# Layer-norm statistics of both norms moved from the vector engine to accumulating activations on the scalar engine, with the scalar and GpSimd schedules reordered

A Trainium2 kernel in raw Bass, reviewed for correctness before it was run.

## The reference

~~~python
import numpy as np
import jax
import jax.numpy as jnp
def _softmax(x, axis=-1):
    return jax.nn.softmax(x, axis=axis)
def _gelu(x):
    return jax.nn.gelu(x, approximate=True)
def _silu(x):
    return jax.nn.silu(x)
def _sigmoid(x):
    return jax.nn.sigmoid(x)
def _layernorm(x, axis=-1, eps=1e-05):
    m = jnp.mean(x, axis=axis, keepdims=True)
    v = jnp.var(x, axis=axis, keepdims=True)
    return (x - m) / jnp.sqrt(v + eps)
def _scatter_add(tgt, idx, src, axis=0):
    return tgt.at[idx].add(src)
def _segment_sum(src, seg, n):
    return jax.ops.segment_sum(src, seg, n)
kernel_name = 'mk_adaln_d1_jaxref_r8_660649'
def setup_inputs(seed: int=0):
    np.random.seed(seed)
    _w = jnp.asarray
    def _L0_attn_setup():
        import jax, jax.numpy as jnp
        import numpy as np
        B, L, C = (4, 128, 128)
        H = 8
        D = C // H
        MAX_SAMPLES = 32
        HALF_S = MAX_SAMPLES // 2
        S = 2 * HALF_S + 1
        K = 64
        MAX_FREQ = 16.0
        MIN_FREQ = 1.0
        def _silu(v):
            return v * jax.nn.sigmoid(v)
        key = jax.random.key(seed)
        ks = jax.random.split(key, 6)
        x = jax.random.normal(ks[0], (B, L, C), dtype=jnp.float32)
        wave_w = jax.random.normal(ks[1], (2 * H, C), dtype=jnp.float32) * 0.02
        wave_b = jnp.zeros((2 * H,), dtype=jnp.float32)
        kernel_w = jax.random.normal(ks[2], (H * K, C), dtype=jnp.float32) * (0.1 / np.sqrt(C))
        kernel_b = jnp.zeros((H * K,), dtype=jnp.float32)
        out_w = jax.random.normal(ks[3], (C, C), dtype=jnp.float32) * (0.1 / np.sqrt(C))
        return {'x': x, 'wave_w': wave_w, 'wave_b': wave_b, 'kernel_w': kernel_w, 'kernel_b': kernel_b, 'out_w': out_w}
    _L0_attn_in = _L0_attn_setup()
    def _L0_ffn_setup():
        import jax, jax.numpy as jnp
        import numpy as np
        TOP_K = 2
        key = jax.random.key(seed)
        ks = jax.random.split(key, 5)
        B, S, H, E = (2, 128, 128, 8)
        return {'hidden_states': jax.random.normal(ks[0], (B, S, H), dtype=jnp.float32), 'router_w': jax.random.normal(ks[1], (E, H), dtype=jnp.float32) * 0.02, 'router_b': jax.random.normal(ks[2], (E,), dtype=jnp.float32) * 0.02, 'expert_w': jax.random.normal(ks[3], (E, H, H), dtype=jnp.float32) * 0.02, 'expert_b': jax.random.normal(ks[4], (E, H), dtype=jnp.float32) * 0.02}
    _L0_ffn_in = _L0_ffn_setup()
    _L0_c = _w((lambda *s: np.random.randn(*s).astype(np.float32) * 0.05)(16, 128))
    _L0_wmod = _w((lambda *s: np.random.randn(*s).astype(np.float32) * 0.05)(128, 6 * 128) * 128 ** (-0.5))
    _d = {'L0_attn_x': _L0_attn_in['x'], 'L0_attn_wave_w': _L0_attn_in['wave_w'], 'L0_attn_wave_b': _L0_attn_in['wave_b'], 'L0_attn_kernel_w': _L0_attn_in['kernel_w'], 'L0_attn_kernel_b': _L0_attn_in['kernel_b'], 'L0_attn_out_w': _L0_attn_in['out_w'], 'L0_ffn_router_w': _L0_ffn_in['router_w'], 'L0_ffn_router_b': _L0_ffn_in['router_b'], 'L0_ffn_expert_w': _L0_ffn_in['expert_w'], 'L0_ffn_expert_b': _L0_ffn_in['expert_b'], 'L0_c': _L0_c, 'L0_wmod': _L0_wmod}
    _x0 = _d['L0_attn_x']
    _d['L0_attn_x'] = jax.random.normal(jax.random.fold_in(jax.random.key(seed), 1), (16, 256, 128), dtype=_x0.dtype)
    del _x0
    return _d
def reference(L0_attn_x, L0_attn_wave_w, L0_attn_wave_b, L0_attn_kernel_w, L0_attn_kernel_b, L0_attn_out_w, L0_ffn_router_w, L0_ffn_router_b, L0_ffn_expert_w, L0_ffn_expert_b, L0_c, L0_wmod):
    def _L0_attn_ref(x, wave_w, wave_b, kernel_w, kernel_b, out_w):
        import jax, jax.numpy as jnp
        import numpy as np
        B, L, C = (4, 128, 128)
        H = 8
        D = C // H
        MAX_SAMPLES = 32
        HALF_S = MAX_SAMPLES // 2
        S = 2 * HALF_S + 1
        K = 64
        MAX_FREQ = 16.0
        MIN_FREQ = 1.0
        def _silu(v):
            return v * jax.nn.sigmoid(v)
        Bb, Ll, Cc = x.shape
        wave = _silu(x @ wave_w.T + wave_b).reshape(Bb, Ll, 2, H)
        freq = jax.nn.sigmoid(wave[:, :, 0, :]) * (MAX_FREQ - MIN_FREQ) + MIN_FREQ
        phase = jnp.tanh(wave[:, :, 1, :]) * MAX_FREQ
        freq_avg = freq.mean(axis=-1)
        phase_avg = phase.mean(axis=-1)
        kernel = _silu(x @ kernel_w.T + kernel_b).reshape(Bb, Ll, H, K)
        w = kernel[:, :, :, :S]
        s_idx = jnp.arange(S, dtype=x.dtype) - HALF_S
        base = jnp.arange(Ll, dtype=x.dtype)
        pos = base[None, :, None] + s_idx[None, None, :] * freq_avg[:, :, None] + phase_avg[:, :, None]
        pos = jnp.clip(pos, 0.0, Ll - 1.0)
        lo = jnp.floor(pos).astype(jnp.int32)
        hi = jnp.minimum(lo + 1, Ll - 1)
        frac = pos - lo.astype(x.dtype)
        xh = x.reshape(Bb, Ll, H, D)
        b_ix = jnp.arange(Bb)[:, None, None]
        g_lo = xh[b_ix, lo]
        g_hi = xh[b_ix, hi]
        g = g_lo + frac[..., None, None] * (g_hi - g_lo)
        out_h = jnp.einsum('blshd,blhs->blhd', g, w)
        out = out_h.reshape(Bb, Ll, Cc)
        return _silu(out @ out_w.T)
    def _L0_ffn_ref(hidden_states, router_w, router_b, expert_w, expert_b):
        import jax, jax.numpy as jnp
        import numpy as np
        TOP_K = 2
        logits = jnp.einsum('bsh,eh->bse', hidden_states, router_w) + router_b
        routing_weights = jax.nn.softmax(logits, axis=-1)
        _, top_k_indices = jax.lax.top_k(routing_weights, TOP_K)
        E = router_w.shape[0]
        mask = jax.nn.one_hot(top_k_indices, E, dtype=hidden_states.dtype).sum(axis=-2)
        out = jnp.einsum('bse,ehd,bsd->bsh', mask, expert_w, hidden_states)
        out = out + jnp.einsum('bse,eh->bsh', mask, expert_b)
        return out
    x = L0_attn_x
    mod = (_silu(L0_c) @ L0_wmod).reshape(L0_c.shape[0], 6, 1, -1)
    sa, ca, ga, sb, cb, gb = (mod[:, 0], mod[:, 1], mod[:, 2], mod[:, 3], mod[:, 4], mod[:, 5])
    ga = (2 * (ga >= 0) - 1) * jnp.maximum(jnp.abs(ga), 0.25)
    gb = (2 * (gb >= 0) - 1) * jnp.maximum(jnp.abs(gb), 0.25)
    h = _layernorm(x, axis=-1) * (1 + ca) + sa
    x = x + ga * _L0_attn_ref(h, L0_attn_wave_w, L0_attn_wave_b, L0_attn_kernel_w, L0_attn_kernel_b, L0_attn_out_w)
    h = _layernorm(x, axis=-1) * (1 + cb) + sb
    x = x + gb * _L0_ffn_ref(h, L0_ffn_router_w, L0_ffn_router_b, L0_ffn_expert_w, L0_ffn_expert_b)
    return x
_drawn_inputs = setup_inputs
def setup_inputs(seed=0):
    import zlib
    import numpy as np
    out = dict(_drawn_inputs(seed))
    spreads = {'L0_attn_wave_b': (0.0, 0.8), 'L0_attn_kernel_b': (0.0, 0.8)}
    factors = {'L0_attn_wave_w': 8.0,
     'L0_attn_kernel_w': 8.0,
     'L0_attn_out_w': 8.0,
     'L0_ffn_router_b': 2.758,
     'L0_ffn_expert_b': 8.0}
    for name, (base, spread) in spreads.items():
        noise = np.random.default_rng([zlib.crc32(name.encode()), seed]).standard_normal(out[name].shape)
        drawn = base * np.exp(spread * noise) if base else spread * noise
        out[name] = jnp.asarray(drawn.astype(out[name].dtype))
    for name, factor in factors.items():
        out[name] = (out[name] * factor).astype(out[name].dtype)
    return out
~~~

## The kernel before

This version passed the check below.

Parts that the change does not touch are left out, as marked.

~~~python
from contextlib import ExitStack
import numpy as np
import concourse.bass as bass
from concourse import mybir
ALU = mybir.AluOpType
ACT = mybir.ActivationFunctionType
AX = mybir.AxisListType
F32 = mybir.dt.float32
BF16 = mybir.dt.bfloat16
I16 = mybir.dt.int16
P = 128
B, L, C = 16, 256, 128
LT = L // P
H, D = 8, 16
S, HALF = 33, 16
E = 8
EPS = 1e-5
NP = 3
NW = H * S
HG = 3
NG = -(-H // HG)
UNITS = ((0, 1),) + tuple((i, 2) for i in range(1, B - 1, 2)) + ((B - 1, 1),)
NU = len(UNITS)
BT = 2 * LT
BLK = 6
NB = -(-L // BLK)
SHIFT = (20, 28)
STAGES = ((5, 0, 21), (4, 4, 45), (3, 0, 50), (2, 0, 46), (1, 0, 44), (0, 0, 43))
NGRID = 50
WIDE = 64
ROWS = H + 1
RW = ROWS * S
MW = NB * BLK
END = 19
FREQ_MID, FREQ_T = 8.5, 7.5
PHASE = 16.0
ROUND = 12582912.0
def constants():
# ... lines 39 to 50 left out
    c["erow"] = np.broadcast_to(np.arange(NP * E, dtype=np.float32) % E, (P, NP * E)).copy()
    c["pmask"] = (np.arange(NP * E)[:, None] // E == np.arange(NP)[None, :]).astype(np.float32)
    bits = np.repeat(np.array([1 << k for k, _, _ in STAGES], np.int16), NGRID)
    c["bits"] = np.broadcast_to(bits, (P, len(STAGES) * NGRID)).copy()
    return c
PACKS = {
# ... lines 57 to 62 left out
def build(nc, t):
    ctx = ExitStack()
    with ctx:
        def sb(name, shape, dt=F32):
            return ctx.enter_context(nc.sbuf_tensor(name, shape, dt))
        def bank(name):
            return ctx.enter_context(nc.psum_tensor(name, [P, 512], F32))
        def sem(name):
            return ctx.enter_context(nc.semaphore(name))
        packs, at = {}, {}
        for pack, (rows, columns) in PACKS.items():
            if pack == "proj":
                continue
            packs[pack] = sb(pack, [rows, sum(n for _, n in columns)])
            c0 = 0
            for name, n in columns:
# ... lines 79 to 94 left out
        warm = sb("warm", [P, 512], BF16)
        cT = sb("cT", [P, B]); scT = sb("scT", [P, B])
        wmod = sb("wmod", [P, 6 * C])
        modT = sb("modT", [P, 6, B])
        gsT = sb("gsT", [P, B]); gaT = sb("gaT", [P, B])
        gar = sb("gar", [B, C]); gsr = sb("gsr", [B, C]); gaa = sb("gaa", [B, C])
        gab = sb("gab", [P, B, C])
        mhalf = sb("mhalf", [P, BT])
        x = sb("x", [P, B * LT, C])
        st1 = sb("st1", [P, BT, 6]); mv1 = sb("mv1", [P, BT, 2]); ve1 = sb("ve1", [P, BT]); rs1 = sb("rs1", [P, BT])
        mr1 = sb("mr1", [P, BT]); nm1 = sb("nm1", [P, BT])
        xn1 = sb("xn1", [P, BT, C])
        hT = sb("hT", [P, BT * P])
        hs = [sb(f"hs{i}", [P, BT, H, 2 * D]) for i in range(2)]
        T = [sb(f"T{i}", [P, BT, ROWS, WIDE]) for i in range(2)]
        th = sb("th", [P, BT, 2, H]); sums = sb("sums", [P, BT, 2])
        f = sb("f", [P, BT]); lp = sb("lp", [P, BT]); invf = sb("invf", [P, BT]); nlf = sb("nlf", [P, BT])
        u = sb("u", [P, BT, NGRID]); eI = sb("eI", [P, BT, NGRID], I16)
        sc = sb("sc", [P, BT, NB]); sf = sb("sf", [P, BT, NB]); near = sb("near", [P, BT, NB])
        mask = sb("mask", [P, len(STAGES), BT, NGRID], I16)
        lps = sb("lps", [P, BT, 2]); lpe = sb("lpe", [P, BT, 2])
        fe = sb("fe", [P, BT, 2 * END]); kap = sb("kap", [P, BT, 2, END])
        prod = sb("prod", [P, BT, 2, H, END]); endw = sb("endw", [P, BT, 2, H])
        c = sb("c", [P, BT, MW])
        AT = sb("AT", [P, BT, H, MW])
        A = [sb(f"A{i}", [P, LT, H, L]) for i in range(2)]
        aoT = sb("aoT", [P, BT * P])
        y = sb("y", [P, BT, C]); yg = sb("yg", [P, BT, C])
        st2 = sb("st2", [P, BT, 6]); mv2 = sb("mv2", [P, BT, 2]); ve2 = sb("ve2", [P, BT]); rs2 = sb("rs2", [P, BT])
        mr2 = sb("mr2", [P, BT]); nm2 = sb("nm2", [P, BT])
        xn2 = sb("xn2", [P, BT, C])
        h2T = sb("h2T", [P, BT * P])
        lg = sb("lg", [P, BT, E]); top = sb("top", [P, BT, E]); topi = sb("topi", [P, BT, E], mybir.dt.uint32)
        hit = sb("hit", [P, BT, 2, NP * E]); mk = sb("mk", [P, BT, NP * E])
        mkT = sb("mkT", [NP * E, BT * P], BF16)
        mkb = [sb(f"mkb{i}", [P, E, BT * P], BF16) for i in range(2)]
        hm = [sb(f"hm{i}", [P, E, L]) for i in range(2)]
        moeT = sb("moeT", [P, BT * P])
        scratch = nc.dram_tensor("mask_rows", (2, E, BT * P), BF16, kind="Internal").ap()
# ... lines 134 to 138 left out
        pL = bank("pL")
        d_c = sem("d_c"); d_wmod = sem("d_wmod"); d_early = sem("d_early"); d_late = sem("d_late"); d_kb = sem("d_kb")
        d_proj = sem("d_proj"); d_bits = sem("d_bits"); d_exp = sem("d_exp")
        d_x = [sem(f"d_x{i}") for i in range(NU)]
        d_gar = sem("d_gar"); d_gab = sem("d_gab")
        d_mk = sem("d_mk"); d_mkb = [sem(f"d_mkb{i}") for i in range(2)]
        d_out = sem("d_out")
        g_zero = sem("g_zero"); v_zero = sem("v_zero")
        v_kbp = sem("v_kbp"); v_ebp = sem("v_ebp"); v_modT = sem("v_modT"); v_gar = sem("v_gar")
        a_silc = sem("a_silc"); t_mod = sem("t_mod")
        v_bs1 = sem("v_bs1"); v_mv1 = sem("v_mv1"); g_ve1 = sem("g_ve1"); g_rs1 = sem("g_rs1"); a_xn1 = sem("a_xn1")
        v_bs2 = sem("v_bs2"); v_mv2 = sem("v_mv2"); g_ve2 = sem("g_ve2"); g_rs2 = sem("g_rs2"); a_xn2 = sem("a_xn2")
        g_mr1 = sem("g_mr1"); g_nm1 = sem("g_nm1"); g_mr2 = sem("g_mr2"); g_nm2 = sem("g_nm2")
        t_xT = sem("t_xT"); a_hT = sem("a_hT"); t_hb = sem("t_hb"); a_hs = sem("a_hs")
        t_row = sem("t_row"); a_row = sem("a_row"); a_th = sem("a_th")
        v_sum = sem("v_sum"); v_fp = sem("v_fp"); v_inv = sem("v_inv"); v_lin = sem("v_lin"); a_u = sem("a_u")
        v_sR = sem("v_sR"); v_eI = sem("v_eI"); v_sc = sem("v_sc"); v_sf = sem("v_sf"); v_near = sem("v_near")
        v_mask = sem("v_mask"); v_lps = sem("v_lps"); v_lpe = sem("v_lpe"); v_pe = sem("v_pe"); v_kap = sem("v_kap")
        g_v = sem("g_v"); a_abs = sem("a_abs"); a_c = sem("a_c"); g_prod = sem("g_prod")
        v_net = sem("v_net"); v_mult = sem("v_mult"); v_end = sem("v_end"); v_endw = sem("v_endw")
        t_A = sem("t_A"); a_A = sem("a_A"); t_ao = sem("t_ao"); a_ao = sem("a_ao"); t_y = sem("t_y"); a_y = sem("a_y")
        g_yg = sem("g_yg"); g_x2 = sem("g_x2")
        t_x2T = sem("t_x2T"); a_h2T = sem("a_h2T"); t_lg = sem("t_lg"); v_lg = sem("v_lg")
        v_top = sem("v_top"); v_topi = sem("v_topi"); v_hit = sem("v_hit"); v_mk = sem("v_mk")
        t_mk = sem("t_mk"); a_mk = sem("a_mk"); t_mb = sem("t_mb"); v_hm = sem("v_hm")
        t_moe = sem("t_moe"); a_moe = sem("a_moe"); t_out = sem("t_out"); v_out = sem("v_out")
        block = ctx.enter_context(nc.Block())
        N_ZERO = 6
        LAST = NU - 1
# ... lines 168 to 177 left out
        def tiles(n):
            return LT * UNITS[n][1]
        def of_x(n):
            return x[:, LT * before(n):LT * before(n) + tiles(n), :]
        def rows_of(name, n):
            i0, ni = UNITS[n]
            return t[name][i0:i0 + ni].rearrange("b (t p) c -> p (b t) c", p=P)
        def moe_bank(n):
            return pY if n == LAST else pE
        def scale_of(k, n, b):
            return modT[:, k, before(n) + b:before(n) + b + 1]
        def start_of(n, bt, rows, s0, s1):
            c0 = SHIFT[bt % LT]
            return T[n % 2][:, bt, rows, c0 + s0:c0 + s1]
        @block.sync
        def _(sp):
            def load_x(n):
                sp.dma_start(of_x(n), rows_of("x", n)).then_inc(d_x[n], 16)
            load_x(0)
            sp.dma_start(packs["early"][:, :], t["early"]).then_inc(d_early, 16)
            sp.dma_start(bits[:, :, :], t["bits"].rearrange("p (k j) -> p k j", j=NGRID)).then_inc(d_bits, 16)
            load_x(1)
            sp.dma_start(packs["experts"][:, :], t["experts"]).then_inc(d_exp, 16)
# ... lines 201 to 208 left out
            def masks(n):
                if n == LAST:
                    return
                w = tiles(n) * P
# ... lines 213 to 220 left out
            def store(n):
                sp.wait_ge(v_out, n + 1)
                sp.dma_start(rows_of("out", n), of_x(n)).then_inc(d_out, 16)
            for i in range(-2, NU + 2):
                run(i, -1, masks)
                run(i, -2, store)
            sp.wait_ge(d_out, 16 * NU)
        @block.gpsimd
        def _(pool):
            nc.gpsimd.memset(mhalf[:, :], -0.5).then_inc(g_zero, 1)
            nc.gpsimd.memset(proj[:, NW + 2 * H:RW], 0.0).then_inc(g_zero, 1)
            nc.gpsimd.memset(kbl[:, NW + 2 * H:RW], 0.0).then_inc(g_zero, 1)
            for i in range(2):
                nc.gpsimd.memset(hs[i][:, :, :, :], 0.0).then_inc(g_zero, 1)
            nc.gpsimd.memset(T[1][:, :, :, :], 0.0).then_inc(g_zero, 1)
            pool.wait_ge(g_zero, 1)
            def rstd(n, ready, mv, ve, done, rs, out, mr, half, nm, last):
                w = tiles(n)
                pool.wait_ge(ready, n + 1)
                nc.gpsimd.tensor_scalar(ve[:, 0:w], mv[:, 0:w, 1], EPS, None, ALU.add).then_inc(done, 1)
                pool.wait_ge(done, n + 1)
                nc.gpsimd.tensor_tensor(rs[:, 0:w], ve[:, 0:w], mhalf[:, 0:w], ALU.pow).then_inc(out, 1)
                pool.wait_ge(out, n + 1)
                nc.gpsimd.tensor_tensor(mr[:, 0:w], mv[:, 0:w, 0], rs[:, 0:w], ALU.mult).then_inc(half, 1)
                pool.wait_ge(half, n + 1)
                nc.gpsimd.tensor_scalar(nm[:, 0:w], mr[:, 0:w], -1.0, None, ALU.mult).then_inc(last, 1)
            def rstd1(n):
                if n > 0:
                    pool.wait_ge(a_xn1, n)
                rstd(n, v_mv1, mv1, ve1, g_ve1, rs1, g_rs1, mr1, g_mr1, nm1, g_nm1)
            def rstd2(n):
                if n > 0:
                    pool.wait_ge(a_xn2, n)
                rstd(n, v_mv2, mv2, ve2, g_ve2, rs2, g_rs2, mr2, g_mr2, nm2, g_nm2)
            def products(n):
                pool.wait_ge(v_kap, n + 1)
                pool.wait_ge(a_row, LT * before(n + 1))
                if n > 0:
                    pool.wait_ge(v_endw, n)
                for q in range(LT):
                    for side in range(2):
                        s0 = side * (S - END)
                        own = slice(q, tiles(n), LT)
                        c0 = SHIFT[q] + s0
                        ins = nc.gpsimd.tensor_tensor(
                            prod[:, own, side, :, :], T[n % 2][:, own, 0:H, c0:c0 + END],
                            spread(kap[:, own, side, :], [P, UNITS[n][1], H, END], 2), ALU.mult)
                ins.then_inc(g_prod, 1)
            def distance(n):
                w = tiles(n)
                pool.wait_ge(v_near, n + 1)
                if n > 0:
                    pool.wait_ge(v_mult, LT * before(n))
                nc.gpsimd.tensor_tensor(
                    c[:, 0:w, :].rearrange("p a (j r) -> p a j r", r=BLK),
                    spread(mrow.rearrange("p (j r) -> p j r", r=BLK), [P, w, NB, BLK], 1),
                    spread(near[:, 0:w, :], [P, w, NB, BLK], 3), ALU.subtract).then_inc(g_v, 1)
            def gated(n):
                i0, ni = UNITS[n]
                w = tiles(n)
                if n == 0:
                    pool.wait_ge(d_gab, 16)
                pool.wait_ge(a_y, n + 1)
                nc.gpsimd.tensor_tensor(
                    yg[:, 0:w, :].rearrange("p (b t) c -> p b t c", t=LT), y[:, 0:w, :].rearrange("p (b t) c -> p b t c", t=LT),
                    spread(gab[:, i0:i0 + ni, :], [P, ni, LT, C], 2), ALU.mult).then_inc(g_yg, 1)
                pool.wait_ge(g_yg, n + 1)
                nc.gpsimd.tensor_tensor(of_x(n), yg[:, 0:w, :], of_x(n), ALU.add).then_inc(g_x2, 1)
            for i in range(-2, NU + 2):
                run(i, 2, rstd1)
                run(i, -1, gated)
                run(i, -1, rstd2)
                run(i, 1, products)
                run(i, 1, distance)
        @block.scalar
        def _(act):
            act.dma_start(cT[:, :], t["cT"]).then_inc(d_c, 16)
            act.dma_start(wmod[:, :], t["wmod"]).then_inc(d_wmod, 16)
            act.dma_start(kbl[:, 0:NW], t["kbl"].to_broadcast([NP, NW])).then_inc(d_kb, 16)
            wvb = t["wvb"].rearrange("r a -> a r")
            act.dma_start(kbl[:, NW:NW + H], wvb[:, 0:H].to_broadcast([NP, H])).then_inc(d_kb, 16)
            act.dma_start(kbl[:, NW + H:NW + 2 * H], wvb[:, 32:32 + H].to_broadcast([NP, H])).then_inc(d_kb, 16)
            act.wait_ge(d_c, 16)
            nc.scalar.activation(scT[:, :], cT[:, :], ACT.Silu).then_inc(a_silc, 1)
            act.dma_start(proj[:, 0:NW], t["proj"][:, 0:NW]).then_inc(d_proj, 16)
            act.dma_start(proj[:, NW:NW + H], t["proj"][:, NW:NW + H]).then_inc(d_proj, 16)
            act.dma_start(proj[:, NW + H:NW + 2 * H], t["proj"][:, NW + 32:NW + 40]).then_inc(d_proj, 16)
            def normal(n, ready, xn, rs, nm, done):
                act.wait_ge(ready, n + 1)
                for bt in range(tiles(n)):
                    ins = nc.scalar.activation(xn[:, bt, :], of_x(n)[:, bt, :], ACT.Identity,
                                               bias=nm[:, bt:bt + 1], scale=rs[:, bt:bt + 1])
                ins.then_inc(done, 1)
            def norm1(n):
                act.wait_ge(d_x[n], 16)
                if n > 0:
                    act.wait_ge(t_xT, n)
                normal(n, g_nm1, xn1, rs1, nm1, a_xn1)
            def norm2(n):
                if n > 0:
                    act.wait_ge(t_x2T, n)
                normal(n, g_nm2, xn2, rs2, nm2, a_xn2)
            def front_hT(n):
                if n == 0:
                    act.wait_ge(v_modT, 2)
                act.wait_ge(t_xT, n + 1)
                if n > 0:
                    act.wait_ge(t_row, LT * before(n))
                    act.wait_ge(t_hb, n)
                for b in range(UNITS[n][1]):
                    nc.scalar.activation(hT[:, b * L:(b + 1) * L], pX[:, b * L:(b + 1) * L], ACT.Identity,
                                         bias=scale_of(0, n, b), scale=scale_of(1, n, b)).then_inc(a_hT, 1)
            def front_row(n):
                for bt in range(tiles(n)):
# ... lines 335 to 341 left out
                    nc.scalar.activation(start_of(n, bt, slice(0, ROWS), 0, S),
                                         pR[g % 2][:, 0:RW].rearrange("p (h s) -> p h s", s=S), ACT.Silu).then_inc(a_row, 1)
            def front_hs(n):
                w = tiles(n)
                act.wait_ge(t_hb, n + 1)
                if n >= 2:
                    act.wait_ge(t_ao, before(n - 1))
                dst = hs[n % 2][:, 0:w, :, :].rearrange("p t (j a) (q d) -> p (t j) (a q) d", a=2, q=2)[:, :, 0:4:3, :]
                nc.scalar.activation(dst, pX[:, 0:w * C].rearrange("p (x a d) -> p x a d", a=2, d=D), ACT.Copy).then_inc(a_hs, 1)
            def front_wave(n):
                act.wait_ge(a_row, LT * before(n + 1))
                if n > 0:
                    act.wait_ge(v_sum, n)
                for q in range(LT):
                    own = slice(q, tiles(n), LT)
                    wave = T[n % 2][:, own, H, SHIFT[q]:SHIFT[q] + 2 * H]
                    nc.scalar.activation(th[:, own, 0, :], wave[:, :, 0:H], ACT.Tanh, scale=0.5)
                    ins = nc.scalar.activation(th[:, own, 1, :], wave[:, :, H:2 * H], ACT.Tanh)
                ins.then_inc(a_th, 1)
            def front_u(n):
# ... lines 362 to 364 left out
                for bt in range(tiles(n)):
                    ins = nc.scalar.activation(u[:, bt, :], xrow, ACT.Identity, bias=nlf[:, bt:bt + 1],
                                               scale=invf[:, bt:bt + 1])
                ins.then_inc(a_u, 1)
            def front_c(n):
# ... lines 370 to 372 left out
                act.wait_ge(a_abs, n + 1)
                nc.scalar.activation(c[:, 0:w, :], c[:, 0:w, :], ACT.Relu, bias=1.0, scale=-1.0).then_inc(a_c, 1)
            def mid_A(n, b, halves=(0, 1)):
                img = before(n) + b
                if n > 0:
                    act.wait_ge(t_ao, before(n - 1) + min(b, UNITS[n - 1][1] - 1) + 1)
                for m in halves:
                    for j in range(H // 2):
                        k = 4 * m + j
                        act.wait_ge(t_A, 8 * img + k + 1)
                        nc.scalar.activation(A[b][:, m, 2 * j:2 * j + 2, :].rearrange("p h l -> p (h l)"), pT[k % 2][:, :],
                                             ACT.Copy).then_inc(a_A, 1)
            def mid_ao(n):
                w = tiles(n) * P
                act.wait_ge(t_ao, before(n + 1))
                if n > 0:
                    act.wait_ge(t_y, n)
                nc.scalar.activation(aoT[:, 0:w], pY[:, 0:w], ACT.Copy).then_inc(a_ao, 1)
            def mid_y(n):
                w = tiles(n)
# ... lines 393 to 396 left out
            def back_h2T(n):
                act.wait_ge(t_x2T, n + 1)
                if n > 0:
                    act.wait_ge(v_hm, before(n))
                    act.wait_ge(t_lg, n)
                for b in range(UNITS[n][1]):
                    nc.scalar.activation(h2T[:, b * L:(b + 1) * L], pX[:, b * L:(b + 1) * L], ACT.Identity,
                                         bias=scale_of(3, n, b), scale=scale_of(4, n, b)).then_inc(a_h2T, 1)
            def back_mk(n):
                w = tiles(n) * P
                act.wait_ge(t_mk, n + 1)
                if n > 0:
                    act.wait_ge(t_moe, before(n))
                    act.wait_ge(d_mk, 16 * n)
                nc.scalar.activation(mkT[:, 0:w], pL[0:NP * E, 0:w], ACT.Copy).then_inc(a_mk, 1)
            def back_moe(n):
                if n == 0:
# ... lines 414 to 417 left out
                for b in range(UNITS[n][1]):
                    nc.scalar.activation(moeT[:, b * L:(b + 1) * L], moe_bank(n)[:, b * L:(b + 1) * L], ACT.Copy,
                                         scale=scale_of(5, n, b)).then_inc(a_moe, 1)
            for i in range(-2, NU + 2):
                run(i, 1, front_hT)
                second(i, -1, mid_A, 1)
                run(i, -1, mid_ao)
                run(i, -1, mid_y)
                run(i, 1, front_row)
                run(i, 1, front_wave)
                run(i, 0, front_c)
                run(i, 1, front_hs)
                run(i, 1, front_u)
                run(i, -1, norm2)
                run(i, -1, back_h2T)
                if i > LAST:
                    run(i, -1, back_mk)
                run(i, -2, back_moe)
                run(i, 0, mid_A, 0, (0,))
                if i == LAST:
                    run(i, -1, back_mk)
                run(i, 0, mid_A, 0, (1,))
                if i < LAST:
                    run(i, -1, back_mk)
                run(i, 2, norm1)
        @block.vector
        def _(dve):
            def parts_on_partitions(x_, rest, parts, sums_, out, of_part, done):
                nc.vector.tensor_copy(parts[:, 0, :], x_).then_inc(done, 1)
                dve.wait_ge(done, 1)
                nc.vector.tensor_tensor(rest, x_, parts[:, 0, :], ALU.subtract).then_inc(done, 1)
                dve.wait_ge(done, 2)
                nc.vector.tensor_copy(parts[:, 1, :], rest).then_inc(done, 1)
                dve.wait_ge(done, 3)
                nc.vector.tensor_tensor(parts[:, 2, :], rest, parts[:, 1, :], ALU.subtract).then_inc(done, 1)
                nc.vector.tensor_scalar(sums_[:, 0, :], parts[:, 0, :], of_part[:, 0:1], None, ALU.mult).then_inc(done, 1)
                dve.wait_ge(done, 5)
                nc.vector.scalar_tensor_tensor(sums_[:, 1, :], parts[:, 1, :], of_part[:, 1:2], sums_[:, 0, :],
                                               ALU.mult, ALU.add).then_inc(done, 1)
                dve.wait_ge(done, 6)
                nc.vector.scalar_tensor_tensor(out, parts[:, 2, :], of_part[:, 2:3], sums_[:, 1, :],
                                               ALU.mult, ALU.add).then_inc(done, 1)
            def start():
                nc.vector.memset(warm[:, :], 0.0).then_inc(v_zero, 1)
# ... lines 462 to 472 left out
            def modulation():
# ... lines 474 to 476 left out
                dve.wait_ge(v_modT, 1)
                nc.vector.tensor_scalar(modT[:, 1:5:3, :], modT[:, 1:5:3, :], 1.0, None, ALU.add).then_inc(v_modT, 1)
            def gates():
                nc.vector.tensor_scalar(gsT[:, :], modT[:, 5, :], 0.0, 2.0, ALU.is_ge, ALU.mult)
                nc.vector.scalar_tensor_tensor(gaT[:, :], modT[:, 5, :], -1.0, modT[:, 5, :], ALU.mult, ALU.max).then_inc(v_modT, 1)
                dve.wait_ge(v_gar, 1)
                nc.vector.tensor_scalar(gsr[:, :], gar[:, :], 0.0, 2.0, ALU.is_ge, ALU.mult)
                nc.vector.scalar_tensor_tensor(gaa[:, :], gar[:, :], -1.0, gar[:, :], ALU.mult, ALU.max).then_inc(v_gar, 1)
                dve.wait_ge(v_modT, 3)
                nc.vector.tensor_scalar(gaT[:, :], gaT[:, :], 0.25, None, ALU.max).then_inc(v_modT, 1)
                dve.wait_ge(v_gar, 2)
                nc.vector.tensor_scalar(gaa[:, :], gaa[:, :], 0.25, None, ALU.max).then_inc(v_gar, 1)
                dve.wait_ge(v_modT, 4)
                nc.vector.scalar_tensor_tensor(modT[:, 5, :], gsT[:, :], -1.0, gaT[:, :], ALU.add, ALU.mult).then_inc(v_modT, 1)
                dve.wait_ge(v_gar, 3)
                nc.vector.scalar_tensor_tensor(gar[:, :], gsr[:, :], -1.0, gaa[:, :], ALU.add, ALU.mult).then_inc(v_gar, 1)
            def moments(n, st, bs, mv, done):
                for bt in range(tiles(n)):
                    ins = nc.vector.bn_stats(st[:, bt, :], of_x(n)[:, bt, :])
                ins.then_inc(bs, 1)
                dve.wait_ge(bs, n + 1)
                for bt in range(tiles(n)):
                    ins = nc.vector.bn_aggr(mv[:, bt, :], st[:, bt, :])
                ins.then_inc(done, 1)
            def stats1(n):
                dve.wait_ge(d_x[n], 16)
                if n > 0:
                    dve.wait_ge(g_mr1, n)
                moments(n, st1, v_bs1, mv1, v_mv1)
            def line(n):
                w = tiles(n)
                dve.wait_ge(a_th, n + 1)
                nc.vector.tensor_reduce(sums[:, 0:w, :], th[:, 0:w, :, :], AX.X, ALU.add).then_inc(v_sum, 1)
                dve.wait_ge(v_sum, n + 1)
                nc.vector.tensor_scalar(f[:, 0:w], sums[:, 0:w, 0], FREQ_T / H, FREQ_MID, ALU.mult, ALU.add)
                nc.vector.scalar_tensor_tensor(lp[:, 0:w], sums[:, 0:w, 1], PHASE / H, lcol[:, 0:w], ALU.mult,
                                               ALU.add).then_inc(v_fp, 1)
                dve.wait_ge(v_fp, n + 1)
                nc.vector.reciprocal(invf[:, 0:w], f[:, 0:w]).then_inc(v_inv, 1)
                dve.wait_ge(v_inv, n + 1)
                nc.vector.scalar_tensor_tensor(nlf[:, 0:w], lp[:, 0:w], -1.0, invf[:, 0:w], ALU.mult, ALU.mult).then_inc(v_lin, 1)
            def ends_of(n):
                w = tiles(n)
                nc.vector.tensor_tensor(lps[:, 0:w, :], spread(lp[:, 0:w], [P, w, 2], 2), spread(sign, [P, w, 2], 1),
                                        ALU.mult).then_inc(v_lps, 1)
                nc.vector.tensor_tensor(fe[:, 0:w, :], spread(f[:, 0:w], [P, w, 2 * END], 2),
                                        spread(ends, [P, w, 2 * END], 1), ALU.mult)
                dve.wait_ge(v_lps, n + 1)
                nc.vector.tensor_tensor(lpe[:, 0:w, :], lps[:, 0:w, :], spread(edge, [P, w, 2], 1), ALU.add).then_inc(v_lpe, 1)
                dve.wait_ge(v_lpe, n + 1)
                both = fe[:, 0:w, :].rearrange("p a (e s) -> p a e s", e=2)
                nc.vector.tensor_tensor(both, both,
                                        spread(lpe[:, 0:w, :], [P, w, 2, END], 3), ALU.add).then_inc(v_pe, 1)
                dve.wait_ge(v_pe, n + 1)
                if n > 0:
                    dve.wait_ge(g_prod, n)
                nc.vector.tensor_scalar(kap[:, 0:w, :, :], both, 0.0, 1.0, ALU.max, ALU.min).then_inc(v_kap, 1)
            def grid(n):
                w = tiles(n)
                nk = len(STAGES)
                dve.wait_ge(a_u, n + 1)
                nc.vector.tensor_scalar(u[:, 0:w, :], u[:, 0:w, :], ROUND, None, ALU.add).then_inc(v_sR, 1)
                dve.wait_ge(v_sR, n + 1)
                nc.vector.scalar_tensor_tensor(eI[:, 0:w, :], u[:, 0:w, :], ROUND, jcol[:, 0:w, :], ALU.subtract,
                                               ALU.add).then_inc(v_eI, 1)
                nc.vector.tensor_scalar(sc[:, 0:w, :], u[:, 0:w, 0:NB], ROUND, -float(HALF), ALU.subtract, ALU.max).then_inc(v_sc, 1)
                dve.wait_ge(v_eI, n + 1)
                nc.vector.tensor_tensor(mask[:, :, 0:w, :], spread(eI[:, 0:w, :], [P, nk, w, NGRID], 1),
                                        spread(bits[:, :, :], [P, nk, w, NGRID], 2), ALU.bitwise_and).then_inc(v_mask, 1)
                dve.wait_ge(v_sc, n + 1)
                nc.vector.scalar_tensor_tensor(sf[:, 0:w, :], sc[:, 0:w, :], float(HALF), spread(f[:, 0:w], [P, w, NB], 2),
                                               ALU.min, ALU.mult).then_inc(v_sf, 1)
                dve.wait_ge(v_sf, n + 1)
                if n > 0:
                    dve.wait_ge(g_v, n)
                nc.vector.tensor_tensor(near[:, 0:w, :], sf[:, 0:w, :], spread(lp[:, 0:w], [P, w, NB], 2),
                                        ALU.add).then_inc(v_near, 1)
            def network(n, stages):
                for k in stages:
# ... lines 556 to 561 left out
                    w = tiles(n)
                    rows = T[n % 2][:, 0:w, 0:H, :]
                    nc.vector.copy_predicated(rows[:, :, :, j0:j1],
                                              spread(mask[:, k, 0:w, j0:j1], [P, w, H, j1 - j0], 2),
                                              rows[:, :, :, j0 + (1 << bit):j1 + (1 << bit)]).then_inc(v_net, 1)
            def sum_ends(n):
                w = tiles(n)
                dve.wait_ge(g_prod, n + 1)
                nc.vector.tensor_reduce(endw[:, 0:w, :, :], prod[:, 0:w, :, :, :], AX.X, ALU.add).then_inc(v_endw, 1)
            def spread_out(n, b):
                img = before(n) + b
# ... lines 573 to 577 left out
                for bt in range(2 * b, 2 * b + 2):
                    nc.vector.tensor_tensor(
                        AT[:, bt, :, :].rearrange("p h (j r) -> p h j r", r=BLK),
                        spread(T[n % 2][:, bt, 0:H, 0:NB], [P, H, NB, BLK], 3),
                        spread(c[:, bt, :].rearrange("p (j r) -> p j r", r=BLK), [P, H, NB, BLK], 1),
                        ALU.mult).then_inc(v_mult, 1)
                dve.wait_ge(v_mult, LT * (img + 1))
                dve.wait_ge(v_endw, n + 1)
                own = slice(2 * b, 2 * b + 2)
                nc.vector.tensor_copy(AT[:, own, :, 0:L:L - 1].rearrange("p t h e -> p t e h"),
                                      endw[:, own, :, :]).then_inc(v_end, 1)
            def stats2(n):
                dve.wait_ge(g_x2, n + 1)
                if n > 0:
                    dve.wait_ge(g_mr2, n)
                moments(n, st2, v_bs2, mv2, v_mv2)
            def route(n):
                w = tiles(n)
                if n == 0:
                    dve.wait_ge(d_late, 32)
                dve.wait_ge(t_lg, n + 1)
                nc.vector.tensor_tensor(lg[:, 0:w, :], pL[:, 0:w * E].rearrange("p (a e) -> p a e", e=E),
                                        spread(rb[:, :], [P, w, E], 1), ALU.add).then_inc(v_lg, 1)
                dve.wait_ge(v_lg, n + 1)
                for bt in range(w):
# ... lines 603 to 612 left out
                if n > 0:
                    dve.wait_ge(t_mk, n)
                nc.vector.tensor_tensor(mk[:, 0:w, :], hit[:, 0:w, 0, :], hit[:, 0:w, 1, :], ALU.add).then_inc(v_mk, 1)
            def masked(n, b):
                dve.wait_ge(a_h2T, before(n) + b + 1)
                if n > 0:
                    dve.wait_ge(t_moe, before(n - 1) + min(b, UNITS[n - 1][1] - 1) + 1)
                own = h2T[:, b * L:(b + 1) * L]
                if n == LAST:
                    for k, src in enumerate((pT[0], pT[1], pR[0], pR[1])):
                        dve.wait_ge(t_mb, k + 1)
                        nc.vector.tensor_tensor(hm[b][:, 2 * k:2 * k + 2, :], src[:, :].rearrange("p (e l) -> p e l", e=2),
                                                spread(own, [P, 2, L], 1), ALU.mult).then_inc(v_hm, 1)
                    return
                if b == 0:
                    dve.wait_ge(d_mkb[n % 2], 16 * (n // 2 + 1))
                nc.vector.tensor_tensor(hm[b][:, :, :], mkb[n % 2][:, :, b * L:(b + 1) * L],
                                        spread(own, [P, E, L], 1), ALU.mult).then_inc(v_hm, 1)
            def total(n):
                dve.wait_ge(t_out, n + 1)
                nc.vector.tensor_tensor(of_x(n), moe_bank(n)[:, 0:tiles(n) * C].rearrange("p (a c) -> p a c", c=C),
                                        of_x(n),
                                        ALU.add).then_inc(v_out, 1)
            start()
            for i in range(-2, NU + 2):
                run(i, 0, network, range(0, 2))
                run(i, 2, stats1)
                if i == -2:
                    projection_parts()
                    modulation()
                    gates()
                run(i, 0, sum_ends)
                run(i, -2, masked, 0)
                run(i, 0, network, range(2, 4))
                if i > LAST:
                    run(i, -1, stats2)
                second(i, -2, masked, 1)
                run(i, 0, network, range(4, 6))
                if i <= LAST:
                    run(i, -1, stats2)
                run(i, 1, line)
                run(i, 1, ends_of)
                run(i, 0, spread_out, 0)
                run(i, 1, grid)
                run(i, -1, route)
                second(i, 0, spread_out, 1)
                run(i, -2, total)
                if i == 0:
                    expert_parts()
        @block.tensor
        def _(pe):
# ... lines 664 to 675 left out
            def front_xT(n):
                pe.wait_ge(a_xn1, n + 1)
                if n > 0:
                    pe.wait_ge(a_hs, n)
                if n > 2:
                    pe.wait_ge(a_h2T, before(n - 2))
                for bt in range(tiles(n)):
                    ins = nc.tensor.transpose(pX[:, bt * P:(bt + 1) * P], xn1[:, bt, :], ident)
                ins.then_inc(t_xT, 1)
            def front_row(n):
                for bt in range(tiles(n)):
# ... lines 687 to 739 left out
            def back_x2T(n):
                pe.wait_ge(a_xn2, n + 1)
                pe.wait_ge(a_hs, min(n + 3, NU))
                if n > 0:
                    pe.wait_ge(a_h2T, before(n))
                for bt in range(tiles(n)):
                    ins = nc.tensor.transpose(pX[:, bt * P:(bt + 1) * P], xn2[:, bt, :], ident)
                ins.then_inc(t_x2T, 1)
            def back_logits(n):
                if n == 0:
# ... lines 750 to 821 left out
def kernel(L0_attn_x, L0_attn_wave_w, L0_attn_wave_b, L0_attn_kernel_w, L0_attn_kernel_b, L0_attn_out_w,
# ... lines 823 to 826 left out
    K = L0_attn_kernel_w.shape[0] // H
# ... lines 828 to 842 left out
    arrays["eb"] = a(np.tile(np.asarray(L0_ffn_expert_b), (NP, 1)))
# ... lines 844 to 849 left out
    for name, v in arrays.items():
        v = a(v)
        feed[f"in_{name}"] = v
        t[name] = nc.dram_tensor(f"in_{name}", v.shape, mybir.dt.from_np(v.dtype), kind="ExternalInput").ap()
    t["mod"] = nc.dram_tensor("mod_rows", (B, 6, C), F32, kind="Internal").ap()
    t["weights"] = nc.dram_tensor("weights", (NW, L), F32, kind="Internal").ap()
    t["out"] = nc.dram_tensor("out_0", (B, L, C), F32, kind="ExternalOutput").ap()
# ... lines 857 to 860 left out
~~~

## The change

The change takes the mean and variance of both layer norms off the vector queue. The scalar engine now sums each row with a `Copy` activation and `accum_out`, scales the sum to a negative mean, then sums the centred squares with `Square`. GpSimd turns the sum of squares into the reciprocal deviation and multiplies it by the negative mean to give the bias, which saves one step and two semaphores. `front_hs`, `stats1`, `stats2` and `rstd1` are placed so that the new scalar work fills waiting time.

~~~diff
--- before.py
+++ after.py
@@ -100,10 +100,10 @@
         gar = sb("gar", [B, C]); gsr = sb("gsr", [B, C]); gaa = sb("gaa", [B, C])
         gab = sb("gab", [P, B, C])
         mhalf = sb("mhalf", [P, BT])
         x = sb("x", [P, B * LT, C])
-        st1 = sb("st1", [P, BT, 6]); mv1 = sb("mv1", [P, BT, 2]); ve1 = sb("ve1", [P, BT]); rs1 = sb("rs1", [P, BT])
-        mr1 = sb("mr1", [P, BT]); nm1 = sb("nm1", [P, BT])
+        sum1 = sb("sum1", [P, BT]); sq1 = sb("sq1", [P, BT]); ve1 = sb("ve1", [P, BT]); rs1 = sb("rs1", [P, BT])
+        mu1 = sb("mu1", [P, BT]); nm1 = sb("nm1", [P, BT])
         xn1 = sb("xn1", [P, BT, C])
         hT = sb("hT", [P, BT * P])
         hs = [sb(f"hs{i}", [P, BT, H, 2 * D]) for i in range(2)]
         T = [sb(f"T{i}", [P, BT, ROWS, WIDE]) for i in range(2)]
@@ -119,10 +119,10 @@
         AT = sb("AT", [P, BT, H, MW])
         A = [sb(f"A{i}", [P, LT, H, L]) for i in range(2)]
         aoT = sb("aoT", [P, BT * P])
         y = sb("y", [P, BT, C]); yg = sb("yg", [P, BT, C])
-        st2 = sb("st2", [P, BT, 6]); mv2 = sb("mv2", [P, BT, 2]); ve2 = sb("ve2", [P, BT]); rs2 = sb("rs2", [P, BT])
-        mr2 = sb("mr2", [P, BT]); nm2 = sb("nm2", [P, BT])
+        sum2 = sb("sum2", [P, BT]); sq2 = sb("sq2", [P, BT]); ve2 = sb("ve2", [P, BT]); rs2 = sb("rs2", [P, BT])
+        mu2 = sb("mu2", [P, BT]); nm2 = sb("nm2", [P, BT])
         xn2 = sb("xn2", [P, BT, C])
         h2T = sb("h2T", [P, BT * P])
         lg = sb("lg", [P, BT, E]); top = sb("top", [P, BT, E]); topi = sb("topi", [P, BT, E], mybir.dt.uint32)
         hit = sb("hit", [P, BT, 2, NP * E]); mk = sb("mk", [P, BT, NP * E])
@@ -145,11 +145,11 @@
         d_out = sem("d_out")
         g_zero = sem("g_zero"); v_zero = sem("v_zero")
         v_kbp = sem("v_kbp"); v_ebp = sem("v_ebp"); v_modT = sem("v_modT"); v_gar = sem("v_gar")
         a_silc = sem("a_silc"); t_mod = sem("t_mod")
-        v_bs1 = sem("v_bs1"); v_mv1 = sem("v_mv1"); g_ve1 = sem("g_ve1"); g_rs1 = sem("g_rs1"); a_xn1 = sem("a_xn1")
-        v_bs2 = sem("v_bs2"); v_mv2 = sem("v_mv2"); g_ve2 = sem("g_ve2"); g_rs2 = sem("g_rs2"); a_xn2 = sem("a_xn2")
-        g_mr1 = sem("g_mr1"); g_nm1 = sem("g_nm1"); g_mr2 = sem("g_mr2"); g_nm2 = sem("g_nm2")
+        a_sum1 = sem("a_sum1"); a_mu1 = sem("a_mu1"); a_sq1 = sem("a_sq1"); g_ve1 = sem("g_ve1"); g_rs1 = sem("g_rs1"); a_xn1 = sem("a_xn1")
+        a_sum2 = sem("a_sum2"); a_mu2 = sem("a_mu2"); a_sq2 = sem("a_sq2"); g_ve2 = sem("g_ve2"); g_rs2 = sem("g_rs2"); a_xn2 = sem("a_xn2")
+        g_nm1 = sem("g_nm1"); g_nm2 = sem("g_nm2")
         t_xT = sem("t_xT"); a_hT = sem("a_hT"); t_hb = sem("t_hb"); a_hs = sem("a_hs")
         t_row = sem("t_row"); a_row = sem("a_row"); a_th = sem("a_th")
         v_sum = sem("v_sum"); v_fp = sem("v_fp"); v_inv = sem("v_inv"); v_lin = sem("v_lin"); a_u = sem("a_u")
         v_sR = sem("v_sR"); v_eI = sem("v_eI"); v_sc = sem("v_sc"); v_sf = sem("v_sf"); v_near = sem("v_near")
@@ -233,26 +233,24 @@
             for i in range(2):
                 nc.gpsimd.memset(hs[i][:, :, :, :], 0.0).then_inc(g_zero, 1)
             nc.gpsimd.memset(T[1][:, :, :, :], 0.0).then_inc(g_zero, 1)
             pool.wait_ge(g_zero, 1)
-            def rstd(n, ready, mv, ve, done, rs, out, mr, half, nm, last):
+            def rstd(n, ready, sq, ve, done, rs, out, mu, nm, last):
                 w = tiles(n)
                 pool.wait_ge(ready, n + 1)
-                nc.gpsimd.tensor_scalar(ve[:, 0:w], mv[:, 0:w, 1], EPS, None, ALU.add).then_inc(done, 1)
+                nc.gpsimd.tensor_scalar(ve[:, 0:w], sq[:, 0:w], 1.0 / C, EPS, ALU.mult, ALU.add).then_inc(done, 1)
                 pool.wait_ge(done, n + 1)
                 nc.gpsimd.tensor_tensor(rs[:, 0:w], ve[:, 0:w], mhalf[:, 0:w], ALU.pow).then_inc(out, 1)
                 pool.wait_ge(out, n + 1)
-                nc.gpsimd.tensor_tensor(mr[:, 0:w], mv[:, 0:w, 0], rs[:, 0:w], ALU.mult).then_inc(half, 1)
-                pool.wait_ge(half, n + 1)
-                nc.gpsimd.tensor_scalar(nm[:, 0:w], mr[:, 0:w], -1.0, None, ALU.mult).then_inc(last, 1)
+                nc.gpsimd.tensor_tensor(nm[:, 0:w], mu[:, 0:w], rs[:, 0:w], ALU.mult).then_inc(last, 1)
             def rstd1(n):
                 if n > 0:
                     pool.wait_ge(a_xn1, n)
-                rstd(n, v_mv1, mv1, ve1, g_ve1, rs1, g_rs1, mr1, g_mr1, nm1, g_nm1)
+                rstd(n, a_sq1, sq1, ve1, g_ve1, rs1, g_rs1, mu1, nm1, g_nm1)
             def rstd2(n):
                 if n > 0:
                     pool.wait_ge(a_xn2, n)
-                rstd(n, v_mv2, mv2, ve2, g_ve2, rs2, g_rs2, mr2, g_mr2, nm2, g_nm2)
+                rstd(n, a_sq2, sq2, ve2, g_ve2, rs2, g_rs2, mu2, nm2, g_nm2)
             def products(n):
                 pool.wait_ge(v_kap, n + 1)
                 pool.wait_ge(a_row, LT * before(n + 1))
                 if n > 0:
@@ -286,12 +284,12 @@
                     spread(gab[:, i0:i0 + ni, :], [P, ni, LT, C], 2), ALU.mult).then_inc(g_yg, 1)
                 pool.wait_ge(g_yg, n + 1)
                 nc.gpsimd.tensor_tensor(of_x(n), yg[:, 0:w, :], of_x(n), ALU.add).then_inc(g_x2, 1)
             for i in range(-2, NU + 2):
-                run(i, 2, rstd1)
                 run(i, -1, gated)
                 run(i, -1, rstd2)
                 run(i, 1, products)
+                run(i, 2, rstd1)
                 run(i, 1, distance)
         @block.scalar
         def _(act):
             act.dma_start(cT[:, :], t["cT"]).then_inc(d_c, 16)
@@ -304,22 +302,41 @@
             nc.scalar.activation(scT[:, :], cT[:, :], ACT.Silu).then_inc(a_silc, 1)
             act.dma_start(proj[:, 0:NW], t["proj"][:, 0:NW]).then_inc(d_proj, 16)
             act.dma_start(proj[:, NW:NW + H], t["proj"][:, NW:NW + H]).then_inc(d_proj, 16)
             act.dma_start(proj[:, NW + H:NW + 2 * H], t["proj"][:, NW + 32:NW + 40]).then_inc(d_proj, 16)
+            def moments(n, rows, junk, total, summed, mu, meant, sq, done):
+                w = tiles(n)
+                for bt in range(w):
+                    ins = nc.scalar.activation(junk[:, bt, :], rows[:, bt, :], ACT.Copy, accum_out=total[:, bt:bt + 1])
+                ins.then_inc(summed, 1)
+                act.wait_ge(summed, n + 1)
+                nc.scalar.activation(mu[:, 0:w], total[:, 0:w], ACT.Copy, scale=-1.0 / C).then_inc(meant, 1)
+                act.wait_ge(meant, n + 1)
+                for bt in range(w):
+                    ins = nc.scalar.activation(junk[:, bt, :], rows[:, bt, :], ACT.Square, bias=mu[:, bt:bt + 1],
+                                               accum_out=sq[:, bt:bt + 1])
+                ins.then_inc(done, 1)
+            def stats1(n):
+                act.wait_ge(d_x[n], 16)
+                if n > 0:
+                    act.wait_ge(t_xT, n)
+                    act.wait_ge(g_nm1, n)
+                moments(n, of_x(n), xn1, sum1, a_sum1, mu1, a_mu1, sq1, a_sq1)
+            def stats2(n):
+                act.wait_ge(g_x2, n + 1)
+                if n > 0:
+                    act.wait_ge(t_x2T, n)
+                    act.wait_ge(g_nm2, n)
+                moments(n, of_x(n), xn2, sum2, a_sum2, mu2, a_mu2, sq2, a_sq2)
             def normal(n, ready, xn, rs, nm, done):
                 act.wait_ge(ready, n + 1)
                 for bt in range(tiles(n)):
                     ins = nc.scalar.activation(xn[:, bt, :], of_x(n)[:, bt, :], ACT.Identity,
                                                bias=nm[:, bt:bt + 1], scale=rs[:, bt:bt + 1])
                 ins.then_inc(done, 1)
             def norm1(n):
-                act.wait_ge(d_x[n], 16)
-                if n > 0:
-                    act.wait_ge(t_xT, n)
                 normal(n, g_nm1, xn1, rs1, nm1, a_xn1)
             def norm2(n):
-                if n > 0:
-                    act.wait_ge(t_x2T, n)
                 normal(n, g_nm2, xn2, rs2, nm2, a_xn2)
             def front_hT(n):
                 if n == 0:
                     act.wait_ge(v_modT, 2)
@@ -424,16 +441,18 @@
                 run(i, -1, mid_ao)
                 run(i, -1, mid_y)
                 run(i, 1, front_row)
                 run(i, 1, front_wave)
+                run(i, 1, front_hs)
+                run(i, -1, stats2)
                 run(i, 0, front_c)
-                run(i, 1, front_hs)
                 run(i, 1, front_u)
                 run(i, -1, norm2)
                 run(i, -1, back_h2T)
                 if i > LAST:
                     run(i, -1, back_mk)
                 run(i, -2, back_moe)
+                run(i, 2, stats1)
                 run(i, 0, mid_A, 0, (0,))
                 if i == LAST:
                     run(i, -1, back_mk)
                 run(i, 0, mid_A, 0, (1,))
@@ -489,21 +508,8 @@
                 dve.wait_ge(v_modT, 4)
                 nc.vector.scalar_tensor_tensor(modT[:, 5, :], gsT[:, :], -1.0, gaT[:, :], ALU.add, ALU.mult).then_inc(v_modT, 1)
                 dve.wait_ge(v_gar, 3)
                 nc.vector.scalar_tensor_tensor(gar[:, :], gsr[:, :], -1.0, gaa[:, :], ALU.add, ALU.mult).then_inc(v_gar, 1)
-            def moments(n, st, bs, mv, done):
-                for bt in range(tiles(n)):
-                    ins = nc.vector.bn_stats(st[:, bt, :], of_x(n)[:, bt, :])
-                ins.then_inc(bs, 1)
-                dve.wait_ge(bs, n + 1)
-                for bt in range(tiles(n)):
-                    ins = nc.vector.bn_aggr(mv[:, bt, :], st[:, bt, :])
-                ins.then_inc(done, 1)
-            def stats1(n):
-                dve.wait_ge(d_x[n], 16)
-                if n > 0:
-                    dve.wait_ge(g_mr1, n)
-                moments(n, st1, v_bs1, mv1, v_mv1)
             def line(n):
                 w = tiles(n)
                 dve.wait_ge(a_th, n + 1)
                 nc.vector.tensor_reduce(sums[:, 0:w, :], th[:, 0:w, :, :], AX.X, ALU.add).then_inc(v_sum, 1)
@@ -533,8 +539,10 @@
                 nc.vector.tensor_scalar(kap[:, 0:w, :, :], both, 0.0, 1.0, ALU.max, ALU.min).then_inc(v_kap, 1)
             def grid(n):
                 w = tiles(n)
                 nk = len(STAGES)
+                if n == 0:
+                    dve.wait_ge(d_bits, 16)
                 dve.wait_ge(a_u, n + 1)
                 nc.vector.tensor_scalar(u[:, 0:w, :], u[:, 0:w, :], ROUND, None, ALU.add).then_inc(v_sR, 1)
                 dve.wait_ge(v_sR, n + 1)
                 nc.vector.scalar_tensor_tensor(eI[:, 0:w, :], u[:, 0:w, :], ROUND, jcol[:, 0:w, :], ALU.subtract,
@@ -585,13 +593,8 @@
                 dve.wait_ge(v_endw, n + 1)
                 own = slice(2 * b, 2 * b + 2)
                 nc.vector.tensor_copy(AT[:, own, :, 0:L:L - 1].rearrange("p t h e -> p t e h"),
                                       endw[:, own, :, :]).then_inc(v_end, 1)
-            def stats2(n):
-                dve.wait_ge(g_x2, n + 1)
-                if n > 0:
-                    dve.wait_ge(g_mr2, n)
-                moments(n, st2, v_bs2, mv2, v_mv2)
             def route(n):
                 w = tiles(n)
                 if n == 0:
                     dve.wait_ge(d_late, 32)
@@ -635,22 +638,17 @@
                                         ALU.add).then_inc(v_out, 1)
             start()
             for i in range(-2, NU + 2):
                 run(i, 0, network, range(0, 2))
-                run(i, 2, stats1)
                 if i == -2:
                     projection_parts()
                     modulation()
                     gates()
                 run(i, 0, sum_ends)
                 run(i, -2, masked, 0)
                 run(i, 0, network, range(2, 4))
-                if i > LAST:
-                    run(i, -1, stats2)
                 second(i, -2, masked, 1)
                 run(i, 0, network, range(4, 6))
-                if i <= LAST:
-                    run(i, -1, stats2)
                 run(i, 1, line)
                 run(i, 1, ends_of)
                 run(i, 0, spread_out, 0)
                 run(i, 1, grid)
~~~

## The check

The check is the build for the chip, then a run in the instruction-level simulator with its race detector on. The run must end, and the outputs must be finite and agree with the reference within bounds. The ways it can end:

A. it passes
B. a data race: two accesses to the same memory (SBUF, PSUM or DRAM) that nothing orders, a PSUM bank conflict among them
C. a semaphore race: a wait that different increments can meet, or an increment or clear that is not ordered with a wait and can change what the wait sees
D. deadlock or hang: instructions wait on each other for ever, whether the build finds the cycle, the simulator stops, or the run times out
E. NaN or inf turns up in an output or on the way
F. wrong values: finite, but they differ from the reference by more than the check allows
G. a read of memory that was never written or still holds another tile's data, or an access out of bounds
H. the build refuses the kernel: no space, an operand or instruction that the hardware rules do not allow, or a check of the builder such as low-precision accumulation
I. the chip stops the program with an error

## The review, before the run

**Arithmetic.** `mu` is `total * (-1.0 / C)`, so `Square` with `bias=mu` sums (x − mean)². GpSimd forms `sq / C + EPS`, raises it to −0.5, and sets `nm = mu * rs = -mean * rs`. `normal` then computes `x * rs + nm`. The variance is biased, as in `jnp.var`. The two-pass fp32 form is no weaker than `bn_stats`, so router near-ties gain no new exposure. Argument order in `rstd` and `moments` matches both calls.

**Inside `moments`.** The accumulator output is read by a later scalar instruction. The Trainium skill (VectorE page) reports that a ScalarE accumulator output used by the next op without a semaphore is read stale. Here `act.wait_ge(summed, n + 1)` and `act.wait_ge(meant, n + 1)` stand between the steps. The increment sits on the last tile of an in-order engine, as in the old loops.

**`xn1` and `xn2` as scratch.**
- Previous transposes must finish before the scratch writes: `act.wait_ge(t_xT, n)` and `act.wait_ge(t_x2T, n)` moved into `stats1` and `stats2`.
- `Copy` and `Square` both write `junk`; the waits on `summed` and `meant` separate them.
- `norm` writes after `g_nm`, which GpSimd raises only after `a_sq`. Safe.

**`sum`, `mu`, `sq`, `rs`, `nm`.** Trip n overwrites `mu` and `sq` only after `act.wait_ge(g_nm1, n)`, the last GpSimd read of trip n−1. `rs` and `nm` are rewritten after `pool.wait_ge(a_xn1, n)`. The second norm has the same pairs.

**`x`.** `stats1` waits `d_x[n]`; `stats2` waits `g_x2`. `norm1` drops its `d_x` wait but follows `stats1` on the same queue. `total` writes `x` after `t_out`, which descends from `norm2`.

**Counts.** There are nine units. Each new semaphore rises once per unit, to 9, from one engine. Six semaphores leave and six arrive. SBUF use falls.

**Deadlock.**
- Scalar trip i reaches `stats2(i-1)` after `mid_y(i-1)`, which feeds `gated(i-1)`. GpSimd reaches that once `distance(i)` of trip i−1 ends, and this needs nothing from scalar trip i.
- `rstd1(i+2)` now follows `products(i+1)`, which needs `ends_of(i+1)` on the vector engine. That comes before `spread_out(i, 0)` and needs only `front_wave(i+1)`.
- `distance(i+1)` now sits behind `stats1(i+2)`, but `front_c(i+1)` first needs it in trip i+1.
- `front_hs(i+1)` now precedes `front_c(i)`. The tensor queue must reach its `t_hb` producer before `back_x2T(i-1)`, because that waits `a_hs`. `back_x2T(i-1)` must come before the `mid_A(i)` work, because the scalar queue wants `back_h2T(i-1)` first. No cycle.
- Start (i = −2, −1) and tail (i = 9, 10) resolve as well; `stats2(8)` runs in trip 9 after `mid_y(8)`.

**PSUM.** Moving `front_hs` changes only when `pX` is read. `front_xT` still waits `a_hs` and `a_h2T`; `back_x2T` still waits `a_hs`.

**Orderings lost on the vector queue.** This deserves the least trust. The vector engine no longer waits `d_x`, `g_mr` or `g_x2`, and some order may have rested on those.
- `bits`: it was loaded before `load_x(1)`, whose wait used to precede `grid(0)`. The new `dve.wait_ge(d_bits, 16)` closes this.
- `T[0]` zeroing against `front_row(0)`: `front_hT(0)` still waits `v_modT`, which follows `start()`.
- `hs` and `T[1]` zeroing: `norm1(0)` still waits `g_nm1`, raised after the memsets.
- `invf` and `nlf`: `a_th` of the next unit follows the old `front_u`.
- `kap`, `near`, `hm` and `mk` have explicit waits.
- `lcol`, `sign`, `ends`, `edge`: probably in the early pack, reached through the tensor engine's transposes and `a_th`.
- `expert_parts` at i = 0 used to follow the `d_x[2]` wait. Its own wait on `d_exp` is in lines not shown; if it were missing, a race would appear there.

**Builder rules.** `Copy` with a float scale or `accum_out`, and `Square` with a pointer bias, use ordinary fp32 operands. The Trainium skill (ScalarE page) lists scale, bias and an accumulator output for ACTIVATE. A refusal of `Copy` with `accum_out` is a small residual risk.

Chances: A 0.77, B 0.09, C 0.01, D 0.05, E 0.01, F 0.02, G 0.01, H 0.03, I 0.01.

Forecast: A

## The result

The version passed the check.

## An earlier try

An earlier version of this change deadlocked:

~~~text
DeadlockException: Deadlock detected!
simulate(): machine quiescent with 20 timeline(s) still parked — deadlock:
  core 0 I-1596: parked on SemWait { wait: SyncWait { sync_type: semaphore, id: 169, ant_name: Some("a_c"), wait_mode: sem_ge_imm, wait_value: Some(2), wait_reg: None }, receive_overhead_ns: 11 }
  core 0 I-182: parked on SemWait { wait: SyncWait { sync_type: semaphore, id: 133, ant_name: Some("a_sq1"), wait_mode: sem_ge_imm, wait_value: Some(4), wait_reg: None }, receive_overhead_ns: 35 }
  core 0 I-184: parked on DeviceAcquire { device: Engine { engine: Pool, component: WAIT_STAGE }, role: OTHER, parts: DeviceParts { mask: 65535, mode: 0 } }
  core 0 I-186: parked on DeviceAcquire { device: Engine { engine: Pool, component: WAIT_STAGE }, role: OTHER, parts: DeviceParts { mask: 65535, mode: 0 } }
  core 0 I-188: parked on DeviceAcquire { device: Engine { engine: Pool, component: WAIT_STAGE }, role: OTHER, parts: DeviceParts { mask: 65535, mode: 0 } }
  core 0 I-2387: parked on SemWait { wait: SyncWait { sync_type: semaphore, id: 142, ant_name: Some("a_xn2"), wait_mode: sem_ge_imm, wait_value: Some(1), wait_reg: None }, receive_overhead_ns: 12 }
[cut]
~~~

From that version to this one:

~~~diff
--- before.py
+++ after.py
@@ -279,22 +279,22 @@
                 if n == 0:
                     pool.wait_ge(d_gab, 16)
                 pool.wait_ge(a_y, n + 1)
                 nc.gpsimd.tensor_tensor(
                     yg[:, 0:w, :].rearrange("p (b t) c -> p b t c", t=LT), y[:, 0:w, :].rearrange("p (b t) c -> p b t c", t=LT),
                     spread(gab[:, i0:i0 + ni, :], [P, ni, LT, C], 2), ALU.mult).then_inc(g_yg, 1)
                 pool.wait_ge(g_yg, n + 1)
                 nc.gpsimd.tensor_tensor(of_x(n), yg[:, 0:w, :], of_x(n), ALU.add).then_inc(g_x2, 1)
             for i in range(-2, NU + 2):
-                run(i, 2, rstd1)
                 run(i, -1, gated)
                 run(i, -1, rstd2)
                 run(i, 1, products)
+                run(i, 2, rstd1)
                 run(i, 1, distance)
         @block.scalar
         def _(act):
             act.dma_start(cT[:, :], t["cT"]).then_inc(d_c, 16)
             act.dma_start(wmod[:, :], t["wmod"]).then_inc(d_wmod, 16)
             act.dma_start(kbl[:, 0:NW], t["kbl"].to_broadcast([NP, NW])).then_inc(d_kb, 16)
             wvb = t["wvb"].rearrange("r a -> a r")
             act.dma_start(kbl[:, NW:NW + H], wvb[:, 0:H].to_broadcast([NP, H])).then_inc(d_kb, 16)
             act.dma_start(kbl[:, NW + H:NW + 2 * H], wvb[:, 32:32 + H].to_broadcast([NP, H])).then_inc(d_kb, 16)
@@ -445,25 +445,25 @@
                 run(i, 1, front_hs)
                 run(i, -1, stats2)
                 run(i, 0, front_c)
                 run(i, 1, front_u)
                 run(i, -1, norm2)
                 run(i, -1, back_h2T)
                 if i > LAST:
                     run(i, -1, back_mk)
                 run(i, -2, back_moe)
+                run(i, 2, stats1)
                 run(i, 0, mid_A, 0, (0,))
                 if i == LAST:
                     run(i, -1, back_mk)
                 run(i, 0, mid_A, 0, (1,))
                 if i < LAST:
                     run(i, -1, back_mk)
-                run(i, 2, stats1)
                 run(i, 2, norm1)
         @block.vector
         def _(dve):
             def parts_on_partitions(x_, rest, parts, sums_, out, of_part, done):
                 nc.vector.tensor_copy(parts[:, 0, :], x_).then_inc(done, 1)
                 dve.wait_ge(done, 1)
                 nc.vector.tensor_tensor(rest, x_, parts[:, 0, :], ALU.subtract).then_inc(done, 1)
                 dve.wait_ge(done, 2)
                 nc.vector.tensor_copy(parts[:, 1, :], rest).then_inc(done, 1)
~~~

## Why

**The queue order decides, and the earlier try shows it.** In that try, each GpSimd trip began with `run(i, 2, rstd1)`, followed by `gated` and `rstd2`. The scalar trip had `run(i, -1, stats2)` near its middle and `run(i, 2, stats1)` near its end.

The printed wait `a_sq1` with `wait_value: Some(4)` is `pool.wait_ge(ready, n + 1)` with n = 3. That is `rstd1(3)`, and since `run(i, 2, ...)` takes unit i + 2, the trip is i = 1.
- On GpSimd, `gated(0)` stands behind `rstd1(3)` in trip 1.
- On the scalar queue, `stats1(3)` stands behind `stats2(0)` in trip 1.
- So `rstd1(3)` waits for `stats1(3)`. `stats2(0)` ahead of it waits at `act.wait_ge(g_x2, n + 1)` for `gated(0)`, which is held behind `rstd1(3)`.

Trip 1 is the first with a unit i − 1, so earlier trips escape. The waits for `a_c` at 2 and `a_xn2` at 1 fit: `front_c(1)` and `norm2(0)` both follow `stats2(0)`. The scalar wait on `g_x2` is not among the printed lines; it is read from the code.

**Why the new order runs.** GpSimd now does `gated(i-1)` first. Its input `a_y` comes from `mid_y(i-1)`, which precedes `stats2(i-1)` on the scalar queue.

`rstd1(i+2)` follows `products(i+1)`. That needs `front_row(i+1)` directly, and `front_wave(i+1)` through `ends_of(i+1)`. Both scalar steps precede `stats1(i+2)` in the same trip. `distance(i+1)` is last, and its consumer `front_c(i+1)` is one scalar trip later.

**The accumulator chain.** `act.wait_ge(summed, n + 1)` and `act.wait_ge(meant, n + 1)` separate the sums, the negative means and the centred squares. The Trainium skill's VectorE page reports stale reads of a ScalarE accumulator output used as the next op's scale without a semaphore. Dropping the `summed` wait would leave an accumulator output read without a semaphore, and dropping the `meant` wait would do the same for the ordinary output `mu` (not run).

**Scratch in `xn1` and `xn2`.** `stats1(i+2)` waits for `t_xT` at i + 2. `front_hT(i+1)` at the head of the same scalar trip already waits for that value through `act.wait_ge(t_xT, n + 1)`. `back_h2T(i-2)` covers `t_x2T` for `stats2(i-1)` in the same way. The moved waits are therefore met on arrival. Moving `stats1` ahead of `front_hT` would make its wait necessary (not run).

**Reuse of `sum`, `mu`, `sq`.** `act.wait_ge(g_nm1, n)` and its twin follow the last GpSimd read of the previous unit. `norm1` and `norm2` of that unit had already waited on the same counts.

**Numbers.** `mu` holds the negative mean, so `bias=mu` centres the squares and `mu * rs` is directly the bias. The old multiplication by −1.0 is gone. Keeping it, or using `1.0 / C` as the scale, would have given wrong values (not run).

**What is not settled.** Two moves separate the tries: `rstd1` on GpSimd and `stats1` on the scalar queue. The GpSimd move alone breaks the cycle by reading; no run isolates it, and no run shows whether the `stats1` move was needed. No run of the changed kernel omits the new `dve.wait_ge(d_bits, 16)`; that nothing else orders `grid(0)` behind the load of `bits` is by reading.

## On a chip

A simulator pass does not show the accuracy of `Square` with `accum_out`, or of GpSimd's `ALU.pow`, on silicon; nothing shown measures them. The ordering rests on explicit semaphore waits in the code and, where a loop increments only on its last tile, on the queue of the engine that runs the loop being in order. The Trainium skill's VectorE page measured that a semaphore removes the stale read of an accumulator output on trn2.

## The review in hindsight

The forecast was right. The deciding step was the deadlock list, which placed `stats2(i-1)` after `mid_y(i-1)` and `gated` at the head of the GpSimd trip, then followed `rstd1(i+2)` behind `products(i+1)`. Those are the positions whose earlier arrangement deadlocked.

Two steps were looser than they read. The review says `ends_of(i+1)` "needs only `front_wave(i+1)`", yet on the vector queue it also stands behind `sum_ends(i)`, both `masked` calls of unit i − 2 and the `network` stages of unit i. The run shows that those resolve, but they had to be walked.

Of the old order for `bits` it named both parts: it was "loaded before `load_x(1)`", and the wait for `load_x(1)` used to precede `grid(0)`. The Trainium skill's DMA page says completion is not FIFO per issuing engine, so that placement alone is not an ordering; the old order also needed the wait for `load_x(1)`, as the review said. The new explicit wait makes the point harmless here.

The review treated the moved `t_xT` and `t_x2T` waits as the guard on the scratch writes. Earlier waits on the scalar queue already cover them.

## What to carry to other kernels

When work moves from one in-order engine to another, list each engine's queue trip by trip, the first and last trips included, and check every wait against what stands ahead of its producer. Here the cycle closed in trip 1, before the steps of unit i − 2 were active. A consumer placed at the head of one queue can deadlock when its new producer sits behind something that needs the rest of that queue. Also list the waits that left the old engine and see what else relied on them; issue order of DMAs on one queue does not by itself show that a load has landed.
